# Rework of the start-up sequence: weight preparation moved behind the first windows' work on SP and the tensor, scalar and vector engines, and score rows issued earlier on the tensor engine

A Trainium2 kernel in raw Bass, reviewed for correctness before it was run.

## The reference

~~~python
import numpy as np
import jax
import jax.numpy as jnp
def _softmax(x, axis=-1):
    return jax.nn.softmax(x, axis=axis)
def _gelu(x):
    return jax.nn.gelu(x, approximate=True)
def _silu(x):
    return jax.nn.silu(x)
def _sigmoid(x):
    return jax.nn.sigmoid(x)
def _layernorm(x, axis=-1, eps=1e-05):
    m = jnp.mean(x, axis=axis, keepdims=True)
    v = jnp.var(x, axis=axis, keepdims=True)
    return (x - m) / jnp.sqrt(v + eps)
def _scatter_add(tgt, idx, src, axis=0):
    return tgt.at[idx].add(src)
def _segment_sum(src, seg, n):
    return jax.ops.segment_sum(src, seg, n)
kernel_name = 'mk_adj_preln_d2_adj_r2_7c07cb'
def setup_inputs(seed: int=0):
    np.random.seed(seed)
    _w = jnp.asarray
    def _rec_inputs():
        import jax
        import jax.numpy as jnp
        _gk = jax.random.key(seed)
        x = -0.0002928 + 1 * jax.random.normal(jax.random.fold_in(_gk, 1), (128, 128, 256), jnp.float32)
        _a = jax.random.bernoulli(jax.random.fold_in(_gk, 2), 0.0625, (128, 128, 128))
        adj = _a.astype(jnp.int32)
        return (x, adj)
    x, adj = _rec_inputs()
    def _L0_gnn_setup():
        import jax, jax.numpy as jnp
        import numpy as np
        L = 3
        D = 256
        B, N = (8, 512)
        EPS = 1e-05
        def layernorm(x, gamma, beta):
            mu = jnp.mean(x, axis=-1, keepdims=True)
            var = jnp.var(x, axis=-1, keepdims=True)
            return (x - mu) * jax.lax.rsqrt(var + EPS) * gamma + beta
        key = jax.random.key(seed)
        ks = jax.random.split(key, 12)
        s = 1.0 / np.sqrt(D)
        node_features = jax.random.normal(ks[0], (B, N, D), dtype=jnp.float32)
        adjacency_matrix = jax.random.randint(ks[1], (B, N, N), 0, 2, dtype=jnp.int32)
        return {'node_features': node_features, 'adjacency_matrix': adjacency_matrix, 'attn_w': jax.random.normal(ks[2], (L, 2 * D), dtype=jnp.float32) * (1.0 / np.sqrt(2 * D)), 'attn_b': jax.random.normal(ks[3], (L,), dtype=jnp.float32) * 0.01, 'W1': jax.random.normal(ks[4], (L, D, 4 * D), dtype=jnp.float32) * s, 'b1': jnp.zeros((L, 4 * D), dtype=jnp.float32), 'W2': jax.random.normal(ks[5], (L, 4 * D, D), dtype=jnp.float32) * (1.0 / np.sqrt(4 * D)), 'b2': jnp.zeros((L, D), dtype=jnp.float32), 'g1': jnp.ones((L, D), dtype=jnp.float32), 'beta1': jnp.zeros((L, D), dtype=jnp.float32), 'g2': jnp.ones((L, D), dtype=jnp.float32), 'beta2': jnp.zeros((L, D), dtype=jnp.float32)}
    _L0_gnn_all = _L0_gnn_setup()
    _L0_gnn_in = {k: v for k, v in _L0_gnn_all.items() if k in ('attn_w', 'attn_b', 'W1', 'b1', 'W2', 'b2', 'g1', 'beta1', 'g2', 'beta2')}
    del _L0_gnn_all
    def _L1_gnn_setup():
        import jax, jax.numpy as jnp
        import numpy as np
        ALPHA = 0.2
        NEG_INF = -1000000000.0
        key = jax.random.key(seed)
        k1, k2, k3, k4, k5 = jax.random.split(key, 5)
        B, N, F_IN, F_OUT = (16, 512, 256, 256)
        graph_input = jax.random.normal(k1, (B, N, F_IN), dtype=jnp.float32)
        adj = jax.random.randint(k2, (B, N, N), 0, 2, dtype=jnp.int32)
        W = jax.random.normal(k3, (F_OUT, F_IN), dtype=jnp.float32) * (1.414 / np.sqrt(F_IN))
        a1 = jax.random.normal(k4, (F_OUT, 1), dtype=jnp.float32) * 0.1
        a2 = jax.random.normal(k5, (F_OUT, 1), dtype=jnp.float32) * 0.1
        return {'graph_input': graph_input, 'adj': adj, 'W': W, 'a1': a1, 'a2': a2}
    _L1_gnn_all = _L1_gnn_setup()
    _L1_gnn_in = {k: v for k, v in _L1_gnn_all.items() if k in ('W', 'a1', 'a2')}
    del _L1_gnn_all
    return {'x': x, 'adj': adj, 'L0_gnn_attn_w': _L0_gnn_in['attn_w'], 'L0_gnn_attn_b': _L0_gnn_in['attn_b'], 'L0_gnn_W1': _L0_gnn_in['W1'], 'L0_gnn_b1': _L0_gnn_in['b1'], 'L0_gnn_W2': _L0_gnn_in['W2'], 'L0_gnn_b2': _L0_gnn_in['b2'], 'L0_gnn_g1': _L0_gnn_in['g1'], 'L0_gnn_beta1': _L0_gnn_in['beta1'], 'L0_gnn_g2': _L0_gnn_in['g2'], 'L0_gnn_beta2': _L0_gnn_in['beta2'], 'L1_gnn_W': _L1_gnn_in['W'], 'L1_gnn_a1': _L1_gnn_in['a1'], 'L1_gnn_a2': _L1_gnn_in['a2']}
def reference(x, adj, L0_gnn_attn_w, L0_gnn_attn_b, L0_gnn_W1, L0_gnn_b1, L0_gnn_W2, L0_gnn_b2, L0_gnn_g1, L0_gnn_beta1, L0_gnn_g2, L0_gnn_beta2, L1_gnn_W, L1_gnn_a1, L1_gnn_a2):
    import jax
    import jax.numpy as jnp
    def _L0_gnn_ref(node_features, adjacency_matrix, attn_w, attn_b, W1, b1, W2, b2, g1, beta1, g2, beta2):
        import jax, jax.numpy as jnp
        import numpy as np
        L = 3
        D = 256
        B, N = (8, 512)
        EPS = 1e-05
        def layernorm(x, gamma, beta):
            mu = jnp.mean(x, axis=-1, keepdims=True)
            var = jnp.var(x, axis=-1, keepdims=True)
            return (x - mu) * jax.lax.rsqrt(var + EPS) * gamma + beta
        n = adjacency_matrix.shape[-1]
        mask = adjacency_matrix.astype(jnp.float32) + jnp.eye(n, dtype=jnp.float32) > 0
        x = node_features
        d = x.shape[-1]
        for l in range(attn_w.shape[0]):
            si = x @ attn_w[l, :d]
            sj = x @ attn_w[l, d:]
            scores = si[:, :, None] + sj[:, None, :] + attn_b[l]
            scores = jnp.where(scores >= 0, scores, 0.2 * scores)
            scores = jnp.where(mask, scores, -jnp.inf)
            attn = jax.nn.softmax(scores, axis=-1)
            agg = jnp.einsum('bij,bjd->bid', attn, x)
            h = layernorm(x + agg, g1[l], beta1[l])
            ff = jax.nn.gelu(h @ W1[l] + b1[l], approximate=False) @ W2[l] + b2[l]
            x = layernorm(h + ff, g2[l], beta2[l])
        return x
    def _L1_gnn_ref(graph_input, adj, W, a1, a2):
        import jax, jax.numpy as jnp
        import numpy as np
        ALPHA = 0.2
        NEG_INF = -1000000000.0
        h = jnp.einsum('bnf,of->bno', graph_input, W)
        f1 = h @ a1
        f2 = h @ a2
        e = f1 + jnp.swapaxes(f2, 1, 2)
        e = jax.nn.leaky_relu(e, negative_slope=ALPHA)
        scores = jnp.where(adj == 0, NEG_INF, e)
        attn = jax.nn.softmax(scores, axis=2)
        h_prime = jnp.einsum('bnm,bmf->bnf', attn, graph_input)
        return jax.nn.elu(h_prime)
    h = jnp.maximum(_layernorm(x, axis=-1), 0.0)
    x = x + _L0_gnn_ref(h, adj, L0_gnn_attn_w, L0_gnn_attn_b, L0_gnn_W1, L0_gnn_b1, L0_gnn_W2, L0_gnn_b2, L0_gnn_g1, L0_gnn_beta1, L0_gnn_g2, L0_gnn_beta2)
    h = jnp.maximum(_layernorm(x, axis=-1), 0.0)
    x = x + _L1_gnn_ref(h, adj, L1_gnn_W, L1_gnn_a1, L1_gnn_a2)
    return x
_drawn_inputs = setup_inputs
def setup_inputs(seed=0):
    import zlib
    import numpy as np
    out = dict(_drawn_inputs(seed))
    spreads = {'L0_gnn_b1': (0.0, 0.1),
     'L0_gnn_b2': (0.0, 0.1),
     'L0_gnn_g1': (1.0, 0.2),
     'L0_gnn_beta1': (0.0, 0.1),
     'L0_gnn_g2': (1.0, 0.2),
     'L0_gnn_beta2': (0.0, 0.1)}
    factors = {'L0_gnn_attn_b': 64.0}
    for name, (base, spread) in spreads.items():
        noise = np.random.default_rng([zlib.crc32(name.encode()), seed]).standard_normal(out[name].shape)
        drawn = base * np.exp(spread * noise) if base else spread * noise
        out[name] = jnp.asarray(drawn.astype(out[name].dtype))
    for name, factor in factors.items():
        out[name] = (out[name] * factor).astype(out[name].dtype)
    return out
~~~

## The kernel before

This version passed the check below.

Parts that the change does not touch are left out, as marked.

~~~python
from contextlib import ExitStack
import concourse.bass as bass
from concourse import mybir
ALU = mybir.AluOpType
ACT = mybir.ActivationFunctionType
AX_X = mybir.AxisListType.X
F32 = mybir.dt.float32
F16 = mybir.dt.float16
BF16 = mybir.dt.bfloat16
I32 = mybir.dt.int32
P = 128
EPS = 1e-5
SLOPE = 0.2
BIG = float(2.0 ** 100)
WSCALE = 64.0
LEAST = -3.0e38
GB = 4
SLOTS = 4
FIRST = -3
def graph_networks_kernel(nc, x, adj, attn_w, attn_b, W1, b1, W2, b2, g1, beta1, g2, beta2,
                          L1_W, L1_a1, L1_a2, out):
    B, NODES, D = x.shape
    L = attn_w.shape[0]
    F = W1.shape[2]
    assert NODES == P and D == 2 * P and F % P == 0 and B % (GB * SLOTS) == 0
    KD = D // P
    MF = F // P
    T = GB * P
    PER = L * SLOTS
    ITERS = B // (GB * SLOTS)
    STAGES = ITERS * PER
    GROUPS = ITERS * SLOTS
    LAG1 = PER - 2
    assert L == 3 and ITERS >= 3
    LAST = 3 * GROUPS + LAG1
# ... lines 36 to 39 left out
    def has(it, k):
        return not isinstance(it, int) or 0 <= it * PER + k < STAGES
    def has_group(it, s):
        return not isinstance(it, int) or 0 <= it * SLOTS + s < GROUPS
    def layer(k):
        return (k % PER) // SLOTS
# ... lines 46 to 49 left out
    def walk(eng, window):
        for k in range(FIRST, PER):
            window(0, k)
        with eng.Fori(1, ITERS - 1) as it:
# ... lines 54 to 57 left out
    with ExitStack() as ctx:
        def sb(name, shape, dt=F32):
            return ctx.enter_context(nc.sbuf_tensor(name, [P] + shape, dt))
        def bank(name):
            return ctx.enter_context(nc.psum_tensor(name, [P, T], F32))
        def sem(name):
            return ctx.enter_context(nc.semaphore(name))
        psH = [bank(f"psH{i}") for i in range(2)]
        psY = [bank(f"psY{i}") for i in range(2)]
        psG = [bank(f"psG{i}") for i in range(2)]
# ... lines 68 to 81 left out
        l1a = sb("l1a", [KD, 2])
        uu = sb("uu", [2, D])
        ident = sb("ident", [P])
        mhalf = sb("mhalf", [GB])
# ... lines 86 to 90 left out
        mask0 = [sb(f"mask0_{i}", [GB, P], BF16) for i in range(SLOTS)]
        scol = [sb(f"scol{i}", [2 * GB]) for i in range(SLOTS)]
        junk = sb("junk", [2 * GB, D], BF16)
        vv = sb("vv", [GB, P])
# ... lines 95 to 135 left out
        stage_w = [g[:].rearrange("p a b -> p (a b)").bitcast(F32) for g in (ghi, glo)]
        consts_in = sem("consts_in")
        stage_in = [sem(f"stage_in{i}") for i in range(2)]
        x_in = sem("x_in")
# ... lines 140 to 142 left out
        out_st = [sem(f"out_st{i}") for i in range(2)]
        made = sem("made")
        zeroed = sem("zeroed")
        carrier = sem("carrier")
        b1_ps = sem("b1_ps")
        b1_ok = sem("b1_ok")
        uu_ps = sem("uu_ps")
        uu_ok = sem("uu_ok")
        scaled = sem("scaled")
        w_hi = sem("w_hi")
# ... lines 153 to 156 left out
        mask0_ok = sem("mask0_ok")
        score_cols = sem("score_cols")
        sj_ps = sem("sj_ps")
        masked = sem("masked")
        soft_small = sem("soft_small")
# ... lines 162 to 170 left out
        h_hi = sem("h_hi")
        h_lo = sem("h_lo")
        rb_ok = sem("rb_ok")
        ffn1_ps = sem("ffn1_ps")
# ... lines 175 to 189 left out
        l_sj = sem("l_sj")
        l_masked = sem("l_masked")
        l_soft = sem("l_soft")
        l_exps = sem("l_exps")
# ... lines 194 to 205 left out
        CONSTS = 10 * L + 3
# ... lines 207 to 212 left out
        def _(sp):
            def piece(n):
                if n >= 2:
                    sp.wait_ge(w_ok, n - 1)
# ... lines 217 to 219 left out
            def load_nodes(it, s):
                if not isinstance(it, int) or it * SLOTS + s >= 1:
                    sp.wait_ge(relu_ok, group(it, s, 1, 0))
                apart(sp)
                sp.dma_start(xin[:], grp(x_dram, it, s)).then_inc(x_in, 16)
            def load_edges(it, s):
                if not isinstance(it, int) or it * SLOTS + s >= 1:
                    sp.wait_ge(mask0_ok, group(it, s - 1, 3, 1))
                apart(sp)
                sp.dma_start(adjin[:], grp(adj_dram, it, s)).then_inc(adj_in, 16)
            load_nodes(0, 0)
            load_edges(0, 0)
            for l in range(L):
                for src, dst in ((b1, b1raw), (g1, g1col), (beta1, be1col)):
                    with nc.allow_non_contiguous_dma(reason="a small constant"):
                        sp.dma_start(dst[:, l, :], src[l].rearrange("(k p) -> p k", p=P)).then_inc(consts_in, 16)
                for dst, src in ((rows[:, l, 0], g1[l:l + 1]), (rows[:, l, 1], beta1[l:l + 1]),
                                 (rows[:, l, 2], g2[l:l + 1]), (rows[:, l, 3], beta2[l:l + 1]),
                                 (b2row[:, l, :], b2[l:l + 1]),
                                 (rows[:, l, 4:6], attn_w[l:l + 1])):
                    dst = dst if len(dst.shape) == 2 else dst.rearrange("p a d -> p (a d)")
                    sp.dma_start(dst, src.broadcast_to((P, src.shape[1]))).then_inc(consts_in, 16)
                with nc.allow_non_contiguous_dma(reason="a small constant"):
                    sp.dma_start(abias[:, l], attn_b[l:l + 1].rearrange("(a b) -> a b", a=1).broadcast_to((P, 1))).then_inc(consts_in, 16)
            sp.dma_start(l1w[:], L1_W.rearrange("(k p) f -> p k f", p=P)).then_inc(consts_in, 16)
            with nc.allow_non_contiguous_dma(reason="a small constant"):
                for i, a in enumerate((L1_a1, L1_a2)):
                    sp.dma_start(l1a[:, :, i:i + 1], a.rearrange("(k p) o -> p k o", p=P)).then_inc(consts_in, 16)
            piece(0)
            piece(1)
            def window(it, k):
                if isinstance(it, int) and it == 0 and FIRST <= k < FIRST + L - 1:
                    piece(2 * (k - FIRST) + 2)
                    piece(2 * (k - FIRST) + 3)
                if has(it, k + 4) and layer(k + 4) == 0:
                    load_nodes(it, (k + 4) // PER * SLOTS + (k + 4) % PER)
                if has(it, k) and layer(k) == 2:
                    s = k % SLOTS
                    if not isinstance(it, int) or it >= 1:
                        sp.wait_ge(l_out, group(it, s - SLOTS, 2, 2))
                    apart(sp)
                    sp.dma_start(x1[s][:], grp(x_dram, it, s)).then_inc(res_in[s], 16)
                q, phase = l1_of(k + 2)
                if phase == 0 and has_group(it, q):
                    if not isinstance(it, int) or it * SLOTS + q >= 1:
                        sp.wait_ge(mask1_ok, group(it, q, 1, 0))
                    apart(sp)
                    sp.dma_start(adj1[:], grp(adj_dram, it, q)).then_inc(adj1_in, 16)
                q, phase = l1_of(k)
                if phase == 0 and has_group(it, q - 1):
                    sp.wait_ge(l_out, group(it, q - 1, 2, 2))
                    apart(sp)
                    sp.dma_start(grp(out_dram, it, q - 1), ob[(q - 1) % 2][:]).then_inc(out_st[(q - 1) % 2], 16)
                if has(it, k + 4) and layer(k + 4) == 0:
                    load_edges(it, (k + 4) // PER * SLOTS + (k + 4) % PER)
            walk(sp, window)
            for o in out_st:
                sp.wait_ge(o, 16 * (GROUPS // 2))
        @block.tensor
        def _(pe):
            def hidden_bias(l):
                pe.wait_ge(stage_in[0], 16 * (l + 1))
                if l == 0:
                    pe.wait_ge(consts_in, 16 * CONSTS)
                w = stage_w[0].rearrange("p (k f) -> p k f", k=KD)
                if l >= 1:
                    pe.wait_ge(b1_ok, l)
                for m in range(MF):
                    for c in range(KD):
                        last = pe.matmul(psH[0][:, m:m + 1], w[:, c, m * P:(m + 1) * P],
                                         be1col[:, l, c:c + 1], start=(c == 0), stop=(c == KD - 1))
                last.then_inc(b1_ps, 1)
            def folded_scores():
                for i in range(2):
                    for c in range(KD):
                        last = pe.matmul(psH[1][:, i * D:(i + 1) * D],
                                         l1a[:, c, i:i + 1].broadcast_to((P, P)), l1w[:, c, :],
                                         start=(c == 0), stop=(c == KD - 1))
                last.then_inc(uu_ps, 1)
            def score_rows(cols, done):
                for b in range(GB):
                    last = pe.matmul(psT0[:, b * P:(b + 1) * P], cols[:, b:b + 1].broadcast_to((P, P)),
                                     ident[:], start=True, stop=True)
                last.then_inc(done, 1)
            def turn_probs(src, done):
                for b in range(GB):
# ... lines 306 to 312 left out
                        last.then_inc(done, 1)
            def ffn1(it, k, m):
                l, h = layer(k), k % 2
                if m == 0:
                    pe.wait_ge(h_lo, stage(it, k, 2, 2))
                    if isinstance(it, int) and it == 0 and k % SLOTS == 0:
                        pe.wait_ge(w_ok, 2 * l + 2)
                if m >= 2 or has(it, k - 1):
                    pe.wait_ge(gelu_ok, stage(it, k, MF, m - 1))
                n = 0
                for c in range(KD):
                    for w, t in ((w1h, hth), (w1h, htl), (w1l, hth)):
                        last = pe.matmul(psH[m % 2][:], w[:, l, c, m * P:(m + 1) * P], t[h][:, c, :],
                                         start=(n == 0), stop=(n == 3 * KD - 1))
                        n += 1
                last.then_inc(ffn1_ps, 1)
            def ffn2(it, k, c):
                l = layer(k)
                if c == 0 and has(it, k - 1):
                    pe.wait_ge(r_ok, stage(it, k - 1, 2, 2))
                pe.wait_ge(g_ok, stage(it, k, MF, c + 1))
                for b in range(GB):
                    for n, (g, w) in enumerate(((ghi, w2h), (ghi, w2l), (glo, w2h))):
                        last = pe.matmul(psY[b // 2][:, b % 2 * D:(b % 2 + 1) * D],
                                         g[:, c, b * P:(b + 1) * P], w[:, l, c, :],
                                         start=(c == 0 and n == 0 and b % 2 == 0),
                                         stop=(c == MF - 1 and n == 2), skip_group_check=True)
                    if c == MF - 1 and b % 2:
                        last.then_inc(ffn2_ps, 1)
            pe.wait_ge(made, 1)
            hidden_bias(0)
            folded_scores()
            def window(it, k):
                q, phase = l1_of(k)
                l1 = has_group(it, q)
                if isinstance(it, int) and it == 0 and FIRST < k < FIRST + L:
                    hidden_bias(k - FIRST)
                for step in range(MF):
                    if has(it, k):
                        ffn1(it, k, step)
                    if step == 0 and l1 and phase == 1:
                        if has(it, k):
                            pe.wait_ge(h_lo, stage(it, k, 2, 1))
                        pe.wait_ge(l_cols, group(it, q, 2, 1))
                        score_rows(lscol, l_sj)
                    if step == 1 and has(it, k + 1):
                        pe.wait_ge(probs, stage(it, k + 1, 1, 1))
                        turn_probs(e1, pt_ps)
                    if step == 2 and has(it, k + 1):
                        pe.wait_ge(pt_ok, stage(it, k + 1, 1, 1))
                        if phase == 0 and has_group(it, q - 1):
                            pe.wait_ge(l_hp, group(it, q - 1, 2, 2))
                        aggregate(pts, xs[(k + 1) % SLOTS], agg_ps)
                    if step == 3 and l1 and phase == 2:
                        pe.wait_ge(l_probs, group(it, q, 1, 1))
                        turn_probs(le1, l_pt)
                    if step == 5 and l1 and phase == 2:
                        if has(it, k + 1):
                            pe.wait_ge(y_ok, stage(it, k + 1, 4, 2))
                        pe.wait_ge(l_pt_ok, group(it, q, 1, 1))
                        aggregate(lpts, hl, l_agg)
                    if step == 6 and has(it, k + 1):
                        pe.wait_ge(n_ok, stage(it, k + 1, 1, 1))
                        if has(it, k + 2):
                            pe.wait_ge(masked, stage(it, k + 2, 1, 1))
                        elif l1 and phase == 1:
                            pe.wait_ge(l_masked, group(it, q, 1, 1))
                        if l1 and phase == 2:
                            pe.wait_ge(l_pt_ok, group(it, q, 1, 1))
                        for c, ps in enumerate((psT0, psT1)):
                            for b in range(GB):
                                last = pe.transpose(ps[:, b * P:(b + 1) * P], yb[:, b, c * P:(c + 1) * P], ident[:])
                            last.then_inc(nt_ps, 1)
                    if step < 2 and has(it, k - 1):
                        ffn2(it, k - 1, MF - 2 + step)
                    if step >= 2 and has(it, k):
                        ffn2(it, k, step - 2)
                    if step == 3 and has(it, k + 2):
                        if l1 and phase == 1:
                            pe.wait_ge(l_masked, group(it, q, 1, 1))
                        elif has(it, k):
                            pe.wait_ge(h_lo, stage(it, k, 2, 1))
                        pe.wait_ge(score_cols, stage(it, k + 2, 2, 1))
                        score_rows(scol[(k + 2) % SLOTS], sj_ps)
            walk(pe, window)
        @block.scalar
        def _(act):
            def scale_piece(n):
                l = n // 2
                act.wait_ge(stage_in[n % 2], 16 * (l + 1))
                if n % 2 == 0:
                    act.wait_ge(b1_ps, l + 1)
                    for c in range(KD):
                        w = stage_w[0][:, c * F:(c + 1) * F]
                        last = act.activation(w, w, ACT.Copy, scale=g1s[:, l, c:c + 1])
                else:
                    last = act.activation(stage_w[1], stage_w[1], ACT.Copy, scale=WSCALE)
                last.then_inc(scaled, 1)
            def norm(dst, src, ln, func):
                for b in range(GB):
                    last = act.activation(dst[:, b, :], src[:, b, :], func,
                                          bias=ln[:, 3, b:b + 1], scale=ln[:, 1, b:b + 1])
                return last
            def two_exps(v, s, ea_, eb_):
                for b in range(GB):
                    act.activation(ea_[:, b, :], v[:, b, :], ACT.Exp, bias=s[:, 4, b:b + 1])
                for b in range(GB):
                    last = act.activation(eb_[:, b, :], v[:, b, :], ACT.Exp, bias=s[:, 6, b:b + 1], scale=SLOPE)
                return last
            def gelu(it, k, m):
                act.wait_ge(ffn1_ps, stage(it, k, MF, m + 1))
                if has(it, k - 1) or m >= 3:
                    act.wait_ge(g_ok, stage(it, k, MF, m - 2))
                n = (k * MF + m) % 3
                act.activation(gf[n][:], psH[m % 2][:], ACT.Gelu, bias=b1col[:, layer(k), m:m + 1],
                               scale=1.0 / WSCALE).then_inc(gelu_ok, 1)
            act.wait_ge(made, 3)
            act.wait_ge(b1_ps, 1)
            scale_piece(0)
            scale_piece(1)
            def window(it, k):
                q, phase = l1_of(k)
                l1 = has_group(it, q)
                if isinstance(it, int) and it == 0 and FIRST < k < FIRST + L:
                    scale_piece(2 * (k - FIRST))
                    scale_piece(2 * (k - FIRST) + 1)
                if isinstance(it, int) and it == 0 and k == 0:
                    act.wait_ge(b1_ok, L)
                for step in range(MF):
                    if step == 7 and has(it, k + 2):
                        act.wait_ge(soft_small, stage(it, k + 2, 8, 8))
                        two_exps(vv, sm, e1, e2).then_inc(exps, 1)
                    if has(it, k):
                        gelu(it, k, step)
                    if step == 7 and l1 and phase == 2:
                        act.wait_ge(l_min, group(it, q, 1, 1))
                        act.activation(ea[:], ea[:], ACT.Exp).then_inc(l_ea, 1)
                    if step == 1 and has(it, k + 1):
                        act.wait_ge(pt_ps, stage(it, k + 1, 1, 1))
                        act.activation(flat(pts[:]), psT1[:], ACT.Copy).then_inc(pt_ok, 1)
                    if step == 2 and l1 and phase == 0:
                        act.wait_ge(l_small, group(it, q, 4, 4))
                        norm(hl, x1[q % SLOTS], ln3, ACT.Relu).then_inc(l_relu, 1)
                    if step == 2 and has(it, k + 3) and layer(k + 3) == 0:
                        g = (k + 3) // PER * SLOTS + (k + 3) % PER
                        act.wait_ge(p_small, group(it, g, 4, 4))
                        norm(xs[g % SLOTS], xin, ln0, ACT.Relu).then_inc(relu_ok, 1)
                    if step == 3 and l1 and phase == 2:
                        act.wait_ge(l_pt, group(it, q, 1, 1))
                        act.activation(flat(lpts[:]), psT1[:], ACT.Copy).then_inc(l_pt_ok, 1)
                    if step == 3 and has(it, k - 1):
                        act.wait_ge(ln2_small, stage(it, k - 1, 4, 4))
                        norm(rr, rr, ln2, ACT.Identity).then_inc(n2_ok, 1)
                    if step == 2 and l1 and phase == 1:
                        act.wait_ge(l_soft, group(it, q, 7, 7))
                        two_exps(lv, lsm, le1, le2).then_inc(l_exps, 1)
                    if step == 5 and has(it, k + 1):
                        act.wait_ge(ln1_small, stage(it, k + 1, 4, 4))
                        norm(yb, yb, ln1, ACT.Identity).then_inc(n_ok, 1)
                    if step == 6 and has(it, k + 1):
                        for c, ps in enumerate((psT0, psT1)):
                            act.wait_ge(nt_ps, stage(it, k + 1, 2, c + 1))
                            act.activation(hth[(k + 1) % 2][:, c, :], ps[:], ACT.Copy).then_inc(h_hi, 1)
            walk(act, window)
        @block.vector
        def _(dve):
            def split_piece(n):
                l = n // 2
                hi, lo = ((w1h, w1l), (w2h, w2l))[n % 2]
# ... lines 482 to 485 left out
                dve.tensor_tensor(lo, stage_w[n % 2], hi, ALU.subtract).then_inc(w_ok, 1)
            def hidden_bias(l):
                dve.wait_ge(b1_ps, l + 1)
                dve.tensor_tensor(b1col[:, l, :], psH[0][:, 0:MF], b1raw[:, l, :], ALU.add).then_inc(b1_ok, 1)
            def stats(src, st, lo, hi):
                for b in range(lo, hi):
# ... lines 492 to 510 left out
                n = (k * MF + m) % 3
                dve.wait_ge(gelu_ok, stage(it, k, MF, m + 1))
                dve.tensor_copy(ghi[:, m, :], gf[n][:]).then_inc(g_hi, 1)
                dve.wait_ge(g_hi, stage(it, k, MF, m + 1))
                dve.tensor_tensor(glo[:, m, :], gf[n][:], ghi[:, m, :], ALU.subtract).then_inc(g_ok, 1)
            def residual(it, k):
                dve.wait_ge(rb_ok, stage(it, k, 2, 2))
                if has(it, k - 1):
                    dve.wait_ge(x_ok, stage(it, k - 1, 2, 2))
                    if layer(k - 1) == 2:
                        dve.wait_ge(x1_ok, group(it, (k - 1) // PER * SLOTS + (k - 1) % SLOTS, 1, 1))
                for pr in range(2):
                    dve.wait_ge(ffn2_ps, stage(it, k, 2, pr + 1))
                    dst = flat(rr[:, 2 * pr:2 * pr + 2, :])
                    dve.scalar_tensor_tensor(out=dst, in0=psY[pr][:], scalar=1.0 / WSCALE,
                                             in1=flat(rb[k % 2][:, 2 * pr:2 * pr + 2, :]),
                                             op0=ALU.mult, op1=ALU.add).then_inc(r_ok, 1)
            def residual_stats(it, k):
                for pr in range(2):
                    dve.wait_ge(r_ok, stage(it, k, 2, pr + 1))
                    last = stats(rr, st2, 2 * pr, 2 * pr + 2)
                last.then_inc(ln2_stats, 1)
                dve.wait_ge(ln2_stats, stage(it, k, 2, 1))
                mean_var(st2, mv2).then_inc(ln2_stats, 1)
            def probabilities(ea_, eb_, sums):
                for b in range(GB):
                    last = dve.scalar_tensor_tensor(out=ea_[:, b, :], in0=ea_[:, b, :], scalar=1.0,
                                                    in1=eb_[:, b, :], op0=ALU.mult, op1=ALU.max,
                                                    accum_out=sums[:, b:b + 1])
                return last
            dve.wait_ge(consts_in, 16 * CONSTS)
            hidden_bias(0)
            dve.wait_ge(uu_ps, 1)
            dve.tensor_copy(uu[:].rearrange("p a d -> p (a d)"), psH[1][:]).then_inc(uu_ok, 1)
            split_piece(0)
            split_piece(1)
            def window(it, k):
                q, phase = l1_of(k)
                l1 = has_group(it, q)
                if isinstance(it, int) and it == 0 and FIRST < k < FIRST + L:
                    hidden_bias(k - FIRST)
                    split_piece(2 * (k - FIRST))
                    split_piece(2 * (k - FIRST) + 1)
                for step in range(MF):
                    if step == 0 and l1 and phase == 2:
                        dve.wait_ge(l_exps, group(it, q, 1, 1))
                        probabilities(le1, le2, lrsum).then_inc(l_probs, 1)
                    if step == 0 and has(it, k + 3) and layer(k + 3) == 0:
                        g = (k + 3) // PER * SLOTS + (k + 3) % PER
                        dve.wait_ge(x_in, group(it, g, 16, 16))
                        stats(xin, st0, 0, GB).then_inc(p_stats, 1)
                        dve.wait_ge(p_stats, group(it, g, 2, 1))
                        mean_var(st0, mv0).then_inc(p_stats, 1)
                    if step == 1 and l1 and phase == 0:
                        dve.wait_ge(x1_ok, group(it, q, 1, 1))
                        stats(x1[q % SLOTS], st3, 0, GB).then_inc(l_stats, 1)
                        dve.wait_ge(l_stats, group(it, q, 2, 1))
                        mean_var(st3, mv3).then_inc(l_stats, 1)
                    if step == 1 and l1 and phase == 1:
                        dve.wait_ge(l_sj, group(it, q, 1, 1))
                        dve.wait_ge(mask1_ok, group(it, q, 1, 1))
                        mask_rows(mask1, lv, lsm).then_inc(l_masked, 1)
                    if step in (2, 4) and has(it, k + 2):
                        n, h = k + 2, int(step == 4)
                        if h == 0:
                            if layer(n) == 0:
                                dve.wait_ge(relu_ok, group(it, n // PER * SLOTS + n % PER, 1, 1))
                            else:
                                dve.wait_ge(x_ok, stage(it, n - 4, 2, 2))
                            if has(it, n - 1):
                                dve.wait_ge(score_cols, stage(it, n - 1, 2, 2))
                            if has_group(it, q - (phase == 0)):
                                dve.wait_ge(l_cols, group(it, q - (phase == 0), 2, 2))
                        dot_scores(xs[n % SLOTS], (rows[:, layer(n), 5, :], rows[:, layer(n), 4, :]), h,
                                   scol[n % SLOTS]).then_inc(score_cols, 1)
                    if step == 2 and has(it, k - 1):
                        residual_stats(it, k - 1)
# ... lines 588 to 605 left out
                    if step == 4 and has(it, k + 2):
                        dve.wait_ge(sj_ps, stage(it, k + 2, 1, 1))
                        if layer(k + 2) == 0:
                            g = (k + 2) // PER * SLOTS + (k + 2) % PER
                            dve.wait_ge(mask0_ok, group(it, g, 3, 3))
                        mask_rows(mask0[(k + 2) % SLOTS], vv, sm).then_inc(masked, 1)
                    if step in (4, 5) and l1 and phase == 0:
                        h = int(step == 5)
                        if h == 0:
                            if has(it, k + 2):
                                dve.wait_ge(score_cols, stage(it, k + 2, 2, 2))
                            elif has_group(it, q - 1):
                                dve.wait_ge(l_cols, group(it, q - 1, 2, 2))
                            dve.wait_ge(l_relu, group(it, q, 1, 1))
                        dot_scores(hl, (uu[:, 1, :], uu[:, 0, :]), h, lscol).then_inc(l_cols, 1)
                    if step == 5 and l1 and phase == 2:
                        dve.wait_ge(l_probs, group(it, q, 1, 1))
                        dve.reciprocal(lrinv[:], lrsum[:]).then_inc(l_recip, 1)
                        dve.wait_ge(l_recip, group(it, q, 1, 1))
                        for b in range(GB):
                            if b % 2 == 0:
                                dve.wait_ge(l_agg, group(it, q, 2, 1 + b // 2))
                            last = dve.tensor_scalar(hp[:, b, :], psG[b // 2][:, b % 2 * D:(b % 2 + 1) * D],
                                                     lrinv[:, b:b + 1], None, ALU.mult)
                            if b % 2:
                                last.then_inc(l_hp, 1)
                        dve.wait_ge(l_hp, group(it, q, 2, 2))
                        if not isinstance(it, int) or it * SLOTS + q >= 2:
                            dve.wait_ge(out_st[q % 2], it * (16 * SLOTS // 2) + 16 * (q // 2))
                        dve.scalar_tensor_tensor(out=flat(ob[q % 2][:]), in0=flat(hp[:]), scalar=0.0,
                                                 in1=flat(x1[q % SLOTS][:]), op0=ALU.max, op1=ALU.add).then_inc(l_out, 1)
                    if step == 5 and phase == 0 and has_group(it, q - 1):
                        dve.wait_ge(l_out, group(it, q - 1, 2, 1))
                        dve.wait_ge(l_ea, group(it, q - 1, 1, 1))
                        o = flat(ob[(q - 1) % 2][:])
                        dve.scalar_tensor_tensor(out=o, in0=flat(ea[:]), scalar=-1.0,
                                                 in1=o, op0=ALU.add, op1=ALU.add).then_inc(l_out, 1)
                    if step == 7 and has(it, k + 1):
                        for c, ps in enumerate((psT0, psT1)):
                            dve.wait_ge(h_hi, stage(it, k + 1, 2, c + 1))
                            dve.tensor_tensor(htl[(k + 1) % 2][:, c, :], ps[:], hth[(k + 1) % 2][:, c, :],
                                              ALU.subtract).then_inc(h_lo, 1)
                    if step == 7 and has(it, k + 2):
                        dve.wait_ge(exps, stage(it, k + 2, 1, 1))
                        probabilities(e1, e2, rsum).then_inc(probs, 1)
                    if step == 1 and has(it, k - 1):
                        residual(it, k - 1)
                    if has(it, k):
                        gelu_parts(it, k, step)
            walk(dve, window)
        @block.gpsimd
        def _(pool):
            pool.memset(ident[:], 0.0).then_inc(zeroed, 1)
            pool.wait_ge(zeroed, 1)
            pool.affine_select(out=ident[:], in_=ident[:], compare_op=ALU.not_equal, fill=1.0, base=0,
                               pattern=[[-1, P]], channel_multiplier=1).then_inc(made, 1)
            pool.memset(mhalf[:], -0.5).then_inc(made, 1)
            pool.wait_ge(consts_in, 16 * CONSTS)
            apart(pool)
            pool.tensor_scalar(g1s[:], g1col[:], WSCALE, None, ALU.mult).then_inc(made, 1)
            pool.tensor_tensor(rows[:, :, 1, :], rows[:, :, 1, :], b2row, ALU.add).then_inc(made, 1)
            pool.wait_ge(made, 4)
            def inverse_std(mv, ln, s, at):
                apart(pool)
                pool.tensor_scalar(ln[:, 0, :], mv[:, :, 1], EPS, None, ALU.add).then_inc(s, 1)
                pool.wait_ge(s, at(1))
                pool.tensor_tensor(ln[:, 1, :], ln[:, 0, :], mhalf[:], ALU.pow).then_inc(s, 1)
                pool.wait_ge(s, at(2))
                pool.tensor_tensor(ln[:, 2, :], mv[:, :, 0], ln[:, 1, :], ALU.mult).then_inc(s, 1)
                pool.wait_ge(s, at(3))
                apart(pool)
                pool.tensor_scalar(ln[:, 3, :], ln[:, 2, :], -1.0, None, ALU.mult).then_inc(s, 1)
            def shifts(t, c, s, at):
                pool.tensor_tensor(t[:, 1, :], t[:, 0, :], c, ALU.add).then_inc(s, 1)
                pool.wait_ge(s, at(1))
                apart(pool)
                pool.tensor_scalar(t[:, 2, :], t[:, 1, :], SLOPE, None, ALU.mult).then_inc(s, 1)
                pool.tensor_scalar(t[:, 1, :], t[:, 1, :], 0.0, 1.0 - SLOPE, ALU.max, ALU.mult).then_inc(s, 1)
                pool.tensor_scalar(t[:, 5, :], c, SLOPE, None, ALU.mult).then_inc(s, 1)
                pool.wait_ge(s, at(4))
# ... lines 686 to 689 left out
            def window(it, k):
                q, phase = l1_of(k)
                l1 = has_group(it, q)
                if has(it, k + 3) and layer(k + 3) == 0:
                    g = (k + 3) // PER * SLOTS + (k + 3) % PER
                    pool.wait_ge(p_stats, group(it, g, 2, 2))
                    if not isinstance(it, int) or it * SLOTS + g >= 1:
                        pool.wait_ge(relu_ok, group(it, g, 1, 0))
                    inverse_std(mv0, ln0, p_small, lambda j: group(it, g, 4, j))
                if l1 and phase == 0:
                    pool.wait_ge(l_stats, group(it, q, 2, 2))
                    inverse_std(mv3, ln3, l_small, lambda j: group(it, q, 4, j))
                if l1 and phase == 1:
                    pool.wait_ge(l_masked, group(it, q, 1, 1))
                    shifts(lsm, lscol[:, GB:2 * GB], l_soft, lambda j: group(it, q, 7, j))
                if has(it, k - 1):
                    pool.wait_ge(ln2_stats, stage(it, k - 1, 2, 2))
                    inverse_std(mv2, ln2, ln2_small, lambda j: stage(it, k - 1, 4, j))
                if has(it, k + 2) and layer(k + 2) == 0:
# ... lines 709 to 711 left out
                    pool.tensor_scalar(mask0[g % SLOTS][:], adjt[:], 0.0, -BIG, ALU.is_le, ALU.mult).then_inc(mask0_ok, 1)
                if l1 and phase == 0:
                    pool.wait_ge(adj1_in, group(it, q, 16, 16))
                    apart(pool)
# ... lines 716 to 719 left out
                if has(it, k + 2):
                    s = (k + 2) % SLOTS
                    pool.wait_ge(score_cols, stage(it, k + 2, 2, 2))
                    pool.wait_ge(masked, stage(it, k + 2, 1, 1))
                    apart(pool)
                    pool.tensor_scalar(sm[:, 7, :], scol[s][:, GB:2 * GB], abias[:, layer(k + 2), 0:1], None,
                                       ALU.add).then_inc(soft_small, 1)
                    pool.wait_ge(soft_small, stage(it, k + 2, 8, 1))
                    shifts(sm, sm[:, 7, :], soft_small, lambda j: stage(it, k + 2, 8, 1 + j))
                if has(it, k - 1):
# ... lines 730 to 738 left out
                    if last_layer:
# ... lines 740 to 742 left out
                        pool.tensor_tensor(x1[s][:], x1[s][:], rr[:], ALU.add).then_inc(x1_ok, 1)
                if l1 and phase == 2:
                    pool.wait_ge(l_hp, group(it, q, 2, 2))
                    apart(pool)
# ... lines 747 to 764 left out
_INS = ['x', 'adj', 'L0_gnn_attn_w', 'L0_gnn_attn_b', 'L0_gnn_W1', 'L0_gnn_b1', 'L0_gnn_W2', 'L0_gnn_b2',
        'L0_gnn_g1', 'L0_gnn_beta1', 'L0_gnn_g2', 'L0_gnn_beta2', 'L1_gnn_W', 'L1_gnn_a1', 'L1_gnn_a2']
_OUTS = [((128, 128, 256), 'float32')]
def kernel(**inputs):
# ... lines 769 to 774 left out
    for name in _INS:
        a = _np.ascontiguousarray(inputs[name])
        arrays[f"in_{name}_dram"] = a
        args.append(nc.dram_tensor(f"in_{name}_dram", a.shape, _mybir.dt.from_np(a.dtype), kind="ExternalInput").ap())
    for i, (shape, dtype) in enumerate(_OUTS):
        dt = _mybir.dt.from_np(_np.dtype(dtype))
        args.append(nc.dram_tensor(f"out_{i}_dram", shape, dt, kind="ExternalOutput").ap())
# ... lines 782 to 786 left out
~~~

## The change

The change shortens the prologue. Bias folding, weight scaling, hi/lo splitting and the later weight loads no longer run ahead of the first windows. SP and the tensor, scalar and vector engines now do their share at the end of windows FIRST to FIRST+L-1 (SP only to FIRST+L-2), so the first groups' layer norm and scores start while the weights still arrive. The tensor engine also issues stage k+2's score rows earlier in step 3, before the second network's transposes and the `ffn2` matmuls, and waits for `b1_ok` and `uu_ok` once at window 0.

~~~diff
--- before.py
+++ after.py
@@ -247,11 +247,8 @@
                     sp.dma_start(l1a[:, :, i:i + 1], a.rearrange("(k p) o -> p k o", p=P)).then_inc(consts_in, 16)
             piece(0)
             piece(1)
             def window(it, k):
-                if isinstance(it, int) and it == 0 and FIRST <= k < FIRST + L - 1:
-                    piece(2 * (k - FIRST) + 2)
-                    piece(2 * (k - FIRST) + 3)
                 if has(it, k + 4) and layer(k + 4) == 0:
                     load_nodes(it, (k + 4) // PER * SLOTS + (k + 4) % PER)
                 if has(it, k) and layer(k) == 2:
                     s = k % SLOTS
@@ -271,8 +268,11 @@
                     apart(sp)
                     sp.dma_start(grp(out_dram, it, q - 1), ob[(q - 1) % 2][:]).then_inc(out_st[(q - 1) % 2], 16)
                 if has(it, k + 4) and layer(k + 4) == 0:
                     load_edges(it, (k + 4) // PER * SLOTS + (k + 4) % PER)
+                if isinstance(it, int) and it == 0 and FIRST <= k < FIRST + L - 1:
+                    piece(2 * (k - FIRST) + 2)
+                    piece(2 * (k - FIRST) + 3)
             walk(sp, window)
             for o in out_st:
                 sp.wait_ge(o, 16 * (GROUPS // 2))
         @block.tensor
@@ -339,15 +339,14 @@
                                          stop=(c == MF - 1 and n == 2), skip_group_check=True)
                     if c == MF - 1 and b % 2:
                         last.then_inc(ffn2_ps, 1)
             pe.wait_ge(made, 1)
-            hidden_bias(0)
-            folded_scores()
             def window(it, k):
                 q, phase = l1_of(k)
                 l1 = has_group(it, q)
-                if isinstance(it, int) and it == 0 and FIRST < k < FIRST + L:
-                    hidden_bias(k - FIRST)
+                if isinstance(it, int) and it == 0 and k == 0:
+                    pe.wait_ge(b1_ok, L)
+                    pe.wait_ge(uu_ok, 1)
                 for step in range(MF):
                     if has(it, k):
                         ffn1(it, k, step)
                     if step == 0 and l1 and phase == 1:
@@ -362,8 +361,15 @@
                         pe.wait_ge(pt_ok, stage(it, k + 1, 1, 1))
                         if phase == 0 and has_group(it, q - 1):
                             pe.wait_ge(l_hp, group(it, q - 1, 2, 2))
                         aggregate(pts, xs[(k + 1) % SLOTS], agg_ps)
+                    if step == 3 and has(it, k + 2):
+                        if l1 and phase == 1:
+                            pe.wait_ge(l_masked, group(it, q, 1, 1))
+                        elif has(it, k):
+                            pe.wait_ge(h_lo, stage(it, k, 2, 1))
+                        pe.wait_ge(score_cols, stage(it, k + 2, 2, 1))
+                        score_rows(scol[(k + 2) % SLOTS], sj_ps)
                     if step == 3 and l1 and phase == 2:
                         pe.wait_ge(l_probs, group(it, q, 1, 1))
                         turn_probs(le1, l_pt)
                     if step == 5 and l1 and phase == 2:
@@ -386,15 +392,12 @@
                     if step < 2 and has(it, k - 1):
                         ffn2(it, k - 1, MF - 2 + step)
                     if step >= 2 and has(it, k):
                         ffn2(it, k, step - 2)
-                    if step == 3 and has(it, k + 2):
-                        if l1 and phase == 1:
-                            pe.wait_ge(l_masked, group(it, q, 1, 1))
-                        elif has(it, k):
-                            pe.wait_ge(h_lo, stage(it, k, 2, 1))
-                        pe.wait_ge(score_cols, stage(it, k + 2, 2, 1))
-                        score_rows(scol[(k + 2) % SLOTS], sj_ps)
+                if isinstance(it, int) and it == 0 and FIRST <= k < FIRST + L:
+                    hidden_bias(k - FIRST)
+                    if k == FIRST:
+                        folded_scores()
             walk(pe, window)
         @block.scalar
         def _(act):
             def scale_piece(n):
@@ -425,18 +428,11 @@
                     act.wait_ge(g_ok, stage(it, k, MF, m - 2))
                 n = (k * MF + m) % 3
                 act.activation(gf[n][:], psH[m % 2][:], ACT.Gelu, bias=b1col[:, layer(k), m:m + 1],
                                scale=1.0 / WSCALE).then_inc(gelu_ok, 1)
-            act.wait_ge(made, 3)
-            act.wait_ge(b1_ps, 1)
-            scale_piece(0)
-            scale_piece(1)
             def window(it, k):
                 q, phase = l1_of(k)
                 l1 = has_group(it, q)
-                if isinstance(it, int) and it == 0 and FIRST < k < FIRST + L:
-                    scale_piece(2 * (k - FIRST))
-                    scale_piece(2 * (k - FIRST) + 1)
                 if isinstance(it, int) and it == 0 and k == 0:
                     act.wait_ge(b1_ok, L)
                 for step in range(MF):
                     if step == 7 and has(it, k + 2):
@@ -446,8 +442,13 @@
                         gelu(it, k, step)
                     if step == 7 and l1 and phase == 2:
                         act.wait_ge(l_min, group(it, q, 1, 1))
                         act.activation(ea[:], ea[:], ACT.Exp).then_inc(l_ea, 1)
+                if isinstance(it, int) and it == 0 and FIRST <= k < FIRST + L:
+                    if k == FIRST:
+                        act.wait_ge(made, 3)
+                    scale_piece(2 * (k - FIRST))
+                    scale_piece(2 * (k - FIRST) + 1)
                     if step == 1 and has(it, k + 1):
                         act.wait_ge(pt_ps, stage(it, k + 1, 1, 1))
                         act.activation(flat(pts[:]), psT1[:], ACT.Copy).then_inc(pt_ok, 1)
                     if step == 2 and l1 and phase == 0:
@@ -537,21 +538,11 @@
                     last = dve.scalar_tensor_tensor(out=ea_[:, b, :], in0=ea_[:, b, :], scalar=1.0,
                                                     in1=eb_[:, b, :], op0=ALU.mult, op1=ALU.max,
                                                     accum_out=sums[:, b:b + 1])
                 return last
-            dve.wait_ge(consts_in, 16 * CONSTS)
-            hidden_bias(0)
-            dve.wait_ge(uu_ps, 1)
-            dve.tensor_copy(uu[:].rearrange("p a d -> p (a d)"), psH[1][:]).then_inc(uu_ok, 1)
-            split_piece(0)
-            split_piece(1)
             def window(it, k):
                 q, phase = l1_of(k)
                 l1 = has_group(it, q)
-                if isinstance(it, int) and it == 0 and FIRST < k < FIRST + L:
-                    hidden_bias(k - FIRST)
-                    split_piece(2 * (k - FIRST))
-                    split_piece(2 * (k - FIRST) + 1)
                 for step in range(MF):
                     if step == 0 and l1 and phase == 2:
                         dve.wait_ge(l_exps, group(it, q, 1, 1))
                         probabilities(le1, le2, lrsum).then_inc(l_probs, 1)
@@ -651,8 +642,17 @@
                     if step == 1 and has(it, k - 1):
                         residual(it, k - 1)
                     if has(it, k):
                         gelu_parts(it, k, step)
+                if isinstance(it, int) and it == 0 and FIRST <= k < FIRST + L:
+                    if k == FIRST:
+                        dve.wait_ge(consts_in, 16 * CONSTS)
+                    hidden_bias(k - FIRST)
+                    if k == FIRST:
+                        dve.wait_ge(uu_ps, 1)
+                        dve.tensor_copy(uu[:].rearrange("p a d -> p (a d)"), psH[1][:]).then_inc(uu_ok, 1)
+                    split_piece(2 * (k - FIRST))
+                    split_piece(2 * (k - FIRST) + 1)
             walk(dve, window)
         @block.gpsimd
         def _(pool):
             pool.memset(ident[:], 0.0).then_inc(zeroed, 1)
~~~

## The check

The check is the build for the chip, then a run in the instruction-level simulator with its race detector on. The run must end, and the outputs must be finite and agree with the reference within bounds. The ways it can end:

A. it passes
B. a data race: two accesses to the same memory (SBUF, PSUM or DRAM) that nothing orders, a PSUM bank conflict among them
C. a semaphore race: a wait that different increments can meet, or an increment or clear that is not ordered with a wait and can change what the wait sees
D. deadlock or hang: instructions wait on each other for ever, whether the build finds the cycle, the simulator stops, or the run times out
E. NaN or inf turns up in an output or on the way
F. wrong values: finite, but they differ from the reference by more than the check allows
G. a read of memory that was never written or still holds another tile's data, or an access out of bounds
H. the build refuses the kernel: no space, an operand or instruction that the hardware rules do not allow, or a check of the builder such as low-precision accumulation
I. the chip stops the program with an error

## The review, before the run

**Constants used.** D=256, F=1024, so MF=8. L=3, SLOTS=4, PER=12, FIRST=-3. The first windows run with `it=0` and k=-3, -2, -1.

**Least trusted place: the scalar engine's window.** On the tensor and vector engines the new `if isinstance(it, int) and it == 0 and FIRST <= k < FIRST + L:` block follows the whole step loop. On the scalar engine it stands in the middle of the loop body, right after the `l_ea` activation, at the indentation of `for step in range(MF):`. That line closes the loop.

The unchanged lines after it, from `if step == 1 and has(it, k + 1):` to the `h_hi` copies, are indented like `scale_piece(...)`. They now belong to the new `if`. Python accepts this, and `step` holds 7 when they are reached. They test `step` against 1, 2, 3, 5 and 6, so none is ever true. Inside `Fori`, `it` is not an int and the block is skipped as well.

The scalar program therefore emits no increment of `pt_ok`, `l_relu`, `relu_ok`, `l_pt_ok`, `n2_ok`, `l_exps`, `n_ok` or `h_hi`. Only `gelu_ok`, `exps`, `l_ea` and `scaled` survive.

**Trace from the start.**
- SP: the prologue issues group 0's nodes and edges, the constants and pieces 0 and 1. At k=-3, `load_nodes(0, 1)` waits `relu_ok` >= 1. Nothing raises it, so SP stops there. Pieces 2 and 3, now placed after this wait, are not issued either.
- Vector: at k=-3 it computes group 0's stats (`p_stats` 2), then `hidden_bias(0)`, the `uu` copy and splits 0 and 1. At k=-2 step 0 it waits `x_in` >= 32. Only 16 ever arrive.
- GpSimd: at k=-3 `inverse_std` brings `p_small` to 4. At k=-2 it waits `p_stats` >= 4, which stays at 2.
- Scalar: at k=-3 it does `made` >= 3 and `scale_piece(0)` and `(1)`. The `norm(xs..., ACT.Relu)` that should follow `p_small` is absent. At k=-2 step 7 it waits `soft_small` >= 8, which needs GpSimd.
- Tensor: at k=-3 it runs `hidden_bias(0)` and `folded_scores()`. At k=-2 step 3 it waits `score_cols` >= 1, which needs the vector engine.

All five engines are stopped, and no DMA in flight can release any of them.

**Checked and found sound before that point.**
- psH[0]: PE writes it in `hidden_bias`, and the vector engine reads it behind `b1_ps`. The next `hidden_bias(l)` waits `b1_ok` >= l. FFN1 is held by the new `pe.wait_ge(b1_ok, L)`.
- psH[1]: `folded_scores` is read behind `uu_ps`. The new `uu_ok` wait protects it from FFN1.
- Stage buffers: `scale_piece` still waits `stage_in` and, for even pieces, `b1_ps`. SP still waits `w_ok` >= n-1 before reuse. The aliasing `ghi`/`glo` are written only from k=0 on, after the splits at k=-3 to -1, whose reads the vector engine's `w_hi` and `g_hi` waits cover.
- `made`: four increments against waits for 1, 3 and 4; the scalar wait for 3 still precedes the first use of `g1s`.
- `uu` is copied at k=-3 and first read by the second network's scores much later.
- Moved `score_rows`: it keeps its `l_masked` or `h_lo` wait and its `score_cols` wait, and it follows step 2's aggregate as before. `turn_probs` feeds the psT1 copy while the score rows write psT0.
- SP's new order would be acyclic with the relu in place. `relu_ok` 1 needs group 0's stats and the constants, and `mask0_ok` 1 needs group 0's edges as well; those nodes, edges and constants are issued earlier. Pieces 2 and 3 then need `w_ok` 1 and 2 from pieces 0 and 1.

**Other failure kinds.** No unordered access appears among the few instructions that execute. No output is stored, so numerics are never judged. Nothing here breaks an operand rule or the space budget.

Chances: A 2%, B 2%, C 1%, D 92%, E 0.5%, F 1%, G 1%, H 0.5%, I 0%.

Forecast: D.

## The result

The version deadlocked.

~~~text
DeadlockException: Deadlock detected!
simulate(): machine quiescent with 33 timeline(s) still parked — deadlock:
  core 0 I-13906: parked on SemWait { wait: SyncWait { sync_type: semaphore, id: 122, ant_name: Some("p_stats"), wait_mode: sem_ge_imm, wait_value: Some(4), wait_reg: None }, receive_overhead_ns: 8 }
  core 0 I-425: parked on DeviceAcquire { device: Engine { engine: PE, component: WAIT_STAGE }, role: OTHER, parts: DeviceParts { mask: 65535, mode: 0 } }
  core 0 I-425: parked on SemWait { wait: SyncWait { sync_type: semaphore, id: 126, ant_name: Some("score_cols"), wait_mode: sem_ge_imm, wait_value: Some(1), wait_reg: None }, receive_overhead_ns: 29 }
  core 0 I-426: parked on DeviceAcquire { device: Engine { engine: PE, component: WAIT_STAGE }, role: OTHER, parts: DeviceParts { mask: 65535, mode: 0 } }
  core 0 I-427: parked on DeviceAcquire { device: Engine { engine: PE, component: WAIT_STAGE }, role: OTHER, parts: DeviceParts { mask: 65535, mode: 0 } }
  core 0 I-428: parked on DeviceAcquire { device: Engine { engine: PE, component: WAIT_STAGE }, role: OTHER, parts: DeviceParts { mask: 65535, mode: 0 } }
  core 0 I-430: parked on DeviceAcquire { device: Engine { engine: PE, component: WAIT_STAGE }, role: OTHER, parts: DeviceParts { mask: 65535, mode: 0 } }
  core 0 I-7767: parked on SemWait { wait: SyncWait { sync_type: semaphore, id: 129, ant_name: Some("soft_small"), wait_mode: sem_ge_imm, wait_value: Some(8), wait_reg: None }, receive_overhead_ns: 8 }
  core 0 I-7768: parked on DeviceAcquire { device: Engine { engine: Activation, component: WAIT_STAGE }, role: OTHER, parts: DeviceParts { mask: 65535, mode: 0 } }
  core 0 I-7769: parked on DeviceAcquire { device: Engine { engine: Activation, component: WAIT_STAGE }, role: OTHER, parts: DeviceParts { mask: 65535, mode: 0 } }
  core 0 I-7770: parked on DeviceAcquire { device: Engine { engine: Activation, component: WAIT_STAGE }, role: OTHER, parts: DeviceParts { mask: 65535, mode: 0 } }
  core 0 I-7771: parked on DeviceAcquire { device: Engine { engine: Activation, component: WAIT_STAGE }, role: OTHER, parts: DeviceParts { mask: 65535, mode: 0 } }
  core 0 I-7772: parked on DeviceAcquire { device: Engine { engine: Activation, component: WAIT_STAGE }, role: OTHER, parts: DeviceParts { mask: 65535, mode: 0 } }
  core 0 I-7773: parked on DeviceAcquire { device: Engine { engine: Activation, component: WAIT_STAGE }, role: OTHER, parts: DeviceParts { mask: 65535, mode: 0 } }
[cut]
~~~

## The repair

A later version passed the same check. Against the failing version:

~~~diff
--- before.py
+++ after.py
@@ -437,23 +437,18 @@
                 for step in range(MF):
                     if step == 7 and has(it, k + 2):
                         act.wait_ge(soft_small, stage(it, k + 2, 8, 8))
                         two_exps(vv, sm, e1, e2).then_inc(exps, 1)
                     if has(it, k):
                         gelu(it, k, step)
                     if step == 7 and l1 and phase == 2:
                         act.wait_ge(l_min, group(it, q, 1, 1))
                         act.activation(ea[:], ea[:], ACT.Exp).then_inc(l_ea, 1)
-                if isinstance(it, int) and it == 0 and FIRST <= k < FIRST + L:
-                    if k == FIRST:
-                        act.wait_ge(made, 3)
-                    scale_piece(2 * (k - FIRST))
-                    scale_piece(2 * (k - FIRST) + 1)
                     if step == 1 and has(it, k + 1):
                         act.wait_ge(pt_ps, stage(it, k + 1, 1, 1))
                         act.activation(flat(pts[:]), psT1[:], ACT.Copy).then_inc(pt_ok, 1)
                     if step == 2 and l1 and phase == 0:
                         act.wait_ge(l_small, group(it, q, 4, 4))
                         norm(hl, x1[q % SLOTS], ln3, ACT.Relu).then_inc(l_relu, 1)
                     if step == 2 and has(it, k + 3) and layer(k + 3) == 0:
                         g = (k + 3) // PER * SLOTS + (k + 3) % PER
                         act.wait_ge(p_small, group(it, g, 4, 4))
@@ -468,18 +463,23 @@
                         act.wait_ge(l_soft, group(it, q, 7, 7))
                         two_exps(lv, lsm, le1, le2).then_inc(l_exps, 1)
                     if step == 5 and has(it, k + 1):
                         act.wait_ge(ln1_small, stage(it, k + 1, 4, 4))
                         norm(yb, yb, ln1, ACT.Identity).then_inc(n_ok, 1)
                     if step == 6 and has(it, k + 1):
                         for c, ps in enumerate((psT0, psT1)):
                             act.wait_ge(nt_ps, stage(it, k + 1, 2, c + 1))
                             act.activation(hth[(k + 1) % 2][:, c, :], ps[:], ACT.Copy).then_inc(h_hi, 1)
+                if isinstance(it, int) and it == 0 and FIRST <= k < FIRST + L:
+                    if k == FIRST:
+                        act.wait_ge(made, 3)
+                    scale_piece(2 * (k - FIRST))
+                    scale_piece(2 * (k - FIRST) + 1)
             walk(act, window)
         @block.vector
         def _(dve):
             def split_piece(n):
                 l = n // 2
                 hi, lo = ((w1h, w1l), (w2h, w2l))[n % 2]
                 hi, lo = (t[:, l].rearrange("p a b -> p (a b)") for t in (hi, lo))
                 dve.wait_ge(scaled, n + 1)
                 dve.tensor_copy(hi, stage_w[n % 2]).then_inc(w_hi, 1)
~~~

## Which parts matter

Each of these was run through the same check:

- only the part of the repair at lines 446 to 450 (from `if isinstance(it, int) and it == 0 and FIRST <= k < FIRST + L:`) of the failing version: deadlocked, as before
- only the part of the repair at lines 477 to 477 (from `walk(act, window)`) of the failing version: failed with a data race ("RaceCondition: Single-core race (core 0) / READ(ghi) without proper synchronization with prior op WRITE(ghi) which is Activation instruction #1, but this READ is only synchronized with Activation instructions through #0. / Prior Instruction I-7762 : ACT Activation wait:S[b1_ps]>=1 out=[dt.float32@ghi_set:[[2048, 128], [1, 1024]]] in=[dt.float32@ghi_set:[[2048, 128], [1, 1024]], 0, dt.float32@g1s_set:[[6, 128], [1, 1]], 0] func=ActivationFunctionType.Copy ")

## Why

The fault is the place of one block in the scalar engine's `window`. The line `if isinstance(it, int) and it == 0 and FIRST <= k < FIRST + L:` follows the `l_ea` activation, at the indentation of `for step in range(MF):`. It therefore ends the loop body there.

The old lines below it, from `if step == 1 and has(it, k + 1):` to the `h_hi` copies, keep their deeper indentation. They become the body of the new `if` and run after the loop, when `step` is 7. They test for 1, 2, 3, 5 and 6, so none is emitted. For other trips the `if` itself is false: in `Fori` the variable `it` is not an int, and for k >= 0 the range test fails. The scalar program never raises `relu_ok`, `pt_ok`, `n_ok`, `h_hi`, `l_relu`, `l_pt_ok`, `n2_ok` or `l_exps`.

The order of events, with `it=0`:
- SP at k=-3 calls `load_nodes(0, 1)`, whose `sp.wait_ge(relu_ok, group(it, s, 1, 0))` asks for 1. The raiser, the scalar `norm(xs[g % SLOTS], xin, ln0, ACT.Relu).then_inc(relu_ok, 1)`, belonged in the same window and is not in the program.
- The vector engine finishes k=-3 with `p_stats` at 2. At k=-2, group 1, it waits `x_in` >= 32, while only group 0's 16 arrived.
- GpSimd at k=-2 waits `p_stats` >= 4, the value in the message.
- The tensor engine at k=-2, step 3, waits `score_cols` >= 1. The vector engine would raise it later in that window.
- The scalar engine at k=-2, step 7, waits `soft_small` >= 8. GpSimd would raise it later in that window, after its `p_stats` wait.

The three printed waits match. The SP and vector waits are not among the printed lines and come from the code alone.

So the root is an increment that is absent, not two engines that each hold what the other needs. With `relu_ok` missing, the other waits have nothing to end them.

The repair is a single move, printed as two parts. It deletes the block at lines 446 to 450, which gives the lines below back to the step loop. It inserts the same five lines after the loop, before `walk(act, window)`. The whole passed, so it cures the fault and keeps the author's intended order.

Neither part works alone:
- With the deletion alone, no call of `scale_piece` remains. `scaled` never rises, and the vector engine's `dve.wait_ge(scaled, n + 1)` at k=-3 cannot end. That run deadlocked. Its parked waits are not printed, so this chain is read from the code.
- With the insertion alone, both copies run `scale_piece`, in place on the stage buffer. The race on `ghi` names a prior scalar write in `scale_piece`. The reader is not printed. The second pass is the likely one, since it reads what the first wrote and has no new semaphore between them. The first copy still swallows the later lines in that version, so the hang would remain behind the race (not run).

The SP reordering, the moved `score_rows`, the tensor and vector blocks and the `uu_ok` wait are unchanged in the version that passed. They have nothing to do with the fault.

## On a chip

It would hang on a chip too: the increments are absent from the scalar engine's program, so the waits on `relu_ok` and what follows cannot be met. This rests on the code, and on the Trainium skill's page "Debugging Trainium Hangs", which lists an unsatisfiable set of semaphore waits as a cause of kernel hangs.

## The review in hindsight

The review named both the cause and the letter. The deciding step was to read the indentation of the inserted block, not only its contents: "That line closes the loop." It then asked what `step` holds afterwards and listed the increments that disappear.

The trace that followed gave `p_stats` >= 4, `soft_small` >= 8 and `score_cols` >= 1, and all three stand in the tool's message. Its waits for SP and the vector engine are not among the printed lines of that message, so they are neither confirmed nor contradicted.

It also called the new SP order acyclic once the relu is back. The repaired version keeps that order and passed. Nothing in the printed results contradicts the other items it listed as sound.

## What to carry to other kernels

When a block is inserted into a long Python loop that emits instructions, check its indentation against the lines after it: a dedent can end the loop and take the rest of the body into the new `if` without any syntax error. Count, for each semaphore, whether any increment is still emitted, and compare sibling engines that received the same block. When a repair is one move, apply both halves: here the deletion alone deadlocked again, and the insertion alone emitted the in-place scaling twice and raced.
